# A change to a kernel

A Trainium2 kernel in raw Bass. Each change is traced through the code before it is run; then its result is given, and at the end why.

## The inputs

From the reference program:

~~~python
kernel_name = 'mk_flamingo_gated_d1_seqx_r4_7e499d'
~~~

The reference program's inputs, by name, type and shape:

~~~text
x: float32 [16, 128, 512]
ctx_2048: float32 [16, 128, 512]
g_xattn: float32 [1]
g_ffn: float32 [1]
L0_xattn_gamma: float32 []
L0_ffn_down_w: float32 [512, 256]
L0_ffn_down_b: float32 [256]
L0_ffn_up_w: float32 [256, 512]
L0_ffn_up_b: float32 [512]
L0_ffn_router_w: float32 [512, 8]
L0_ffn_router_b: float32 [8]
L0_ffn_shared_w1: float32 [256, 256]
L0_ffn_shared_b1: float32 [256]
L0_ffn_shared_w2: float32 [256, 256]
L0_ffn_shared_b2: float32 [256]
L0_ffn_core_w: float32 [512, 512]
L0_ffn_core_b: float32 [512]
L0_ffn_e0_w1: float32 [256, 256]
L0_ffn_e0_b1: float32 [256]
L0_ffn_e0_w2: float32 [256, 256]
L0_ffn_e0_b2: float32 [256]
L0_ffn_e1_w1: float32 [256, 512]
L0_ffn_e1_b1: float32 [512]
L0_ffn_e1_w2: float32 [512, 256]
L0_ffn_e1_b2: float32 [256]
L0_ffn_e2_w1: float32 [256, 768]
L0_ffn_e2_b1: float32 [768]
L0_ffn_e2_w2: float32 [768, 256]
L0_ffn_e2_b2: float32 [256]
L0_ffn_e3_w1: float32 [256, 1024]
L0_ffn_e3_b1: float32 [1024]
L0_ffn_e3_w2: float32 [1024, 256]
L0_ffn_e3_b2: float32 [256]
L0_ffn_e4_w1: float32 [256, 256]
L0_ffn_e4_b1: float32 [256]
L0_ffn_e4_w2: float32 [256, 256]
L0_ffn_e4_b2: float32 [256]
L0_ffn_e5_w1: float32 [256, 512]
L0_ffn_e5_b1: float32 [512]
L0_ffn_e5_w2: float32 [512, 256]
L0_ffn_e5_b2: float32 [256]
L0_ffn_e6_w1: float32 [256, 768]
L0_ffn_e6_b1: float32 [768]
L0_ffn_e6_w2: float32 [768, 256]
L0_ffn_e6_b2: float32 [256]
L0_ffn_e7_w1: float32 [256, 1024]
L0_ffn_e7_b1: float32 [1024]
L0_ffn_e7_w2: float32 [1024, 256]
L0_ffn_e7_b2: float32 [256]
~~~

## The kernel

This version passes the check below. Parts that the changes do not touch are left out, as marked.

~~~python
from contextlib import ExitStack
import numpy as np
import concourse.bass as bass
from concourse import mybir
F32 = mybir.dt.float32
F16 = mybir.dt.float16
U32 = mybir.dt.uint32
I32 = mybir.dt.int32
ALU = mybir.AluOpType
ACT = mybir.ActivationFunctionType
AX = mybir.AxisListType
P = 128
B, D, L = 16, 128, 512
NH, DH = 8, 16
QUADS = NH // 2
LB = L // P
SCALE = DH ** -0.5
EPS = 1e-5
HID = [256, 512, 768, 1024, 256, 512, 768, 1024]
E = len(HID)
LAT = 256
NT = sum(HID) // P
COST_LAMBDA = 1e-7
TILES = [h // P for h in HID] + [LAT // P]
FIRST = [sum(TILES[:e]) for e in range(E + 1)]
NTS = sum(TILES)
C_W1 = 0
C_W2 = C_W1 + NTS * LAT
C_DOWN = C_W2 + NTS * LAT
C_CORE = C_DOWN + LB * LAT
C_UP = C_CORE + LB * L
NCOL = C_UP + 2 * L
WCH = NCOL // B
PARTS = 3
K_QK = PARTS * DH
R_MAX = K_QK
HALF = 64
K_ID, K_M1, K_M2, K_ME, K_MO, K_PH, K_IOTA, K_COST, K_E = 0, 128, 256, 384, 385, 386, 388, 396, 428
NCONST = 460
G4 = 4
NG = B // G4
BLK = 256
ROWS = B * D
REGION = ROWS + BLK
DUMP = E * REGION
HALVES = [1 if t <= 4 else 2 for t in TILES[:E]]
HBASE = [sum(HALVES[:e]) for e in range(E)]
NJ = (2 * ROWS // BLK + E - 1) * 2 - HALVES.count(1)
# ... lines 49 to 51 left out
META = 16
ROW = 2 * LAT + 2 * META
class Tally:
    def __init__(self, sem, step=1):
        self.sem, self.step, self.value, self.at = sem, step, 0, {}
    def plan(self, *key, n=1):
        self.value += self.step * n
        self.at[key] = self.value
class Clock:
    def __init__(self, eng, period, setup, apart=False):
        self.eng, self.turn, self.period, self.setup = eng, None, period, setup
        self.apart = apart
    def wait(self, tally, *key, apart=False):
        if key not in tally.at:
            assert self.turn is None and key[0] < 0
            return
        v = tally.at[key]
        if self.turn is not None:
            later = (key[0] + self.period,) + key[1:]
            v = v + self.turn * (tally.at[later] - v)
            if apart or self.apart:
                v = self.eng.to_reg(v)
                self.eng.wait_ge(self.setup.sem, self.setup.value)
        self.eng.wait_ge(tally.sem, v)
    def index(self, n):
        return n if self.turn is None else n + self.turn * self.period
# ... lines 78 to 96 left out
def half_columns(b1):
    cols = []
    for e in range(E):
        for s in range(HALVES[e]):
            both = np.zeros((P, 8), np.float32)
            n = min(4, TILES[e] - 4 * s)
            both[:, :n] = b1[e][:, 4 * s:4 * s + n]
            both[:, 4:4 + n] = 1
            cols.append(both)
    return cols
def constants():
# ... lines 108 to 117 left out
    c[:, K_COST:K_COST + 4 * E] = np.tile(np.float32(COST_LAMBDA) * np.array([2 * LAT * h for h in HID], np.float32), 4)
# ... lines 119 to 130 left out
def program(nc, x, ctx_kv, gx, gf, gamma, wall, bcol, b2, rw, rb, upb, coreb, const, ones, out):
    x1s = nc.dram_tensor("x1_rows", [B, P, L], F32, kind="Internal").ap()
    us = nc.dram_tensor("u_rows", [B, P, L], F32, kind="Internal").ap()
    sq = nc.dram_tensor("q_scratch", [B, P, PARTS, L], F16, kind="Internal").ap()
    sk = nc.dram_tensor("k_scratch", [B, P, PARTS, L], F16, kind="Internal").ap()
    sd = nc.dram_tensor("den_scratch", [B, 2, NH, L], F32, kind="Internal").ap()
    with ExitStack() as whole:
        ps = lambda n, s, c: c.enter_context(nc.psum_tensor(n, s, F32))
        sb = lambda n, s, d=F32, c=whole: c.enter_context(nc.sbuf_tensor(n, s, d))
        sem = lambda n: whole.enter_context(nc.semaphore(n))
# ... lines 141 to 153 left out
            def both(name):
                def run(eng):
                    tail, rest = parts_b[name](eng)
                    parts_a[name](eng, tail)
                    rest()
                return run
# ... lines 160 to 164 left out
def attention(nc, c, keep, sb, ps, sem, x, ctx_kv, gx, gf, gamma, wall, const, ones, x1s, us, sq, sk, sd):
    cst, whi, wlo, gate = keep["cst"], keep["whi"], keep["wlo"], keep["gate"]
    ident = cst[:, K_ID:K_ID + P]
    A = lambda n, s, d=F32: sb(n, s, d, c)
# ... lines 169 to 172 left out
    def stacks(i):
        if i:
            A("gap", [P, 3, L])
        own = [A(f"{n}{i}", [P, 2, QUADS // 2, L], F16) for n in ("QS", "KS")]
        return own + [A(f"VT{i}", [P, LB, 2, QUADS, 32])]
# ... lines 178 to 182 left out
    QS, KS, VT = zip(*pair)
# ... lines 184 to 188 left out
    U = [A(f"U{g}", [P, L]) for g in range(2)]
# ... lines 190 to 197 left out
    ring = [ps(f"ring{i}", [P, L], c) for i in range(3)]
    pv = ps("pv", [P, L], c)
    T = lambda n, step=1: Tally(sem(n), step)
    t_cst, t_gates, t_one, t_vt, t_gate = T("a_cst", 16), T("a_gates", 16), T("a_ones", 16), T("a_vt"), T("a_gate")
# ... lines 202 to 209 left out
    t_max, t_dve, t_pool = T("dve_max"), T("dve_small"), T("pool")
    t_cst.plan("all")
    STEPS, BEHIND = 8, 7
# ... lines 213 to 233 left out
    WINDOWS = range(B + 2)
# ... lines 235 to 249 left out
    def dve_small(w):
        return ([(w + 1, "stats"), (w + 1, "aggr")] if w + 1 < B else []) + \
               ([(w - 2, "recip")] if 2 <= w < B else []) + \
               ([(w - 3, "xstats"), (w - 3, "xaggr")] if w >= 3 else []) + \
               ([(w - 2, "recip")] if B <= w < B + 2 else [])
# ... lines 255 to 293 left out
    def over_windows(eng, body, tail, apart=False):
        ck = Clock(eng, 2, t_cst, apart)
        for w in range(-1, 4):
            body(ck, w)
        with eng.Fori(0, (B - 6) // 2) as turn:
            ck.turn = turn
            body(ck, 4)
            body(ck, 5)
        ck.turn = None
        for w in range(B - 2, B + 2):
            tail.get(w, lambda: None)()
            body(ck, w)
    late = {}
    def sync(sp, tail):
        def stack(ck, b, g, side):
            scr, dst, stored = ((sq, QS[b % 2], t_sq), (sk, KS[b % 2], t_sk))[side]
            ck.wait(stored, b)
            ck.wait(t_ring, b - 2, "st", 4 * g + 3, 3)
            for a in range(2):
                src = scr[ck.index(b)].rearrange("(n a g d) r q -> g a (d r) n q", a=2, g=2, d=DH)[g, a]
                sp.dma_start(dst[HALF * a:HALF * a + K_QK, g, :, :], src).then_inc(t_stk[g][b % 2].sem, 16)
        def row_of_ones(i):
            for a in range(2):
                r = HALF * a + R_MAX
                sp.dma_start(KS[i][r:r + 1, :, :, :].rearrange("o g n q -> o (g n q)"), ones[:, 0:QUADS * L]).then_inc(t_one.sem, 16)
        def load_x(ck, b):
            ck.wait(t_pool, b - 2, "qf")
            sp.dma_start(xt[b % 2], x[ck.index(b)]).then_inc(t_x[b % 2].sem, 16)
        def load_ctx(ck, b):
            ck.wait(t_pool, b - 2, "kl")
            ck.wait(t_ring, b - 2, "vt", 1)
            sp.dma_start(ct[b % 2], ctx_kv[ck.index(b)]).then_inc(t_c[b % 2].sem, 16)
        def load_weights(ck, n):
            ck.wait(t_pool, n - 2, "wlo")
            sp.dma_start(wst[n % 2], wall[:, bass.ds(ck.index(n) * WCH, WCH)]).then_inc(t_wl[n % 2].sem, 16)
# ... lines 329 to 395 left out
        def last_x1():
            sp.wait_ge(t_pool.sem, t_pool.at[B - 1, "x1"])
            sp.dma_start(x1s[B - 1], ao[(B - 1) % 2][:, :]).then_inc(t_st.sem, 16)
        def last_u():
            sp.wait_ge(t_pool.sem, t_pool.at[B - 1, "u"])
            sp.dma_start(us[B - 1], un[:, :]).then_inc(t_us.sem, 16)
        late["sync"] = last_x1, last_u
        over_windows(sp, body, tail, apart=True)
    def tensor(pe, tail):
        pe.wait_ge(t_cst.sem, 16)
        def ring_free(ck, key):
            n = place[key] - 3
            if n >= 0:
                ck.wait(t_use, *ring_keys[n])
        def body(ck, w):
            if w < 0:
                return
            for kind, b, *rest in pe_jobs(w):
# ... lines 414 to 424 left out
                elif kind == "st":
                    s, j = rest
                    g, lb = s // 4, s % 4
                    if lb == 0 and j == 0:
                        ck.wait(t_m[g], b)
                        if b == 0 and g == 0:
                            pe.wait_ge(t_one.sem, 16 * 4)
                    key = (b, "st", s, j)
                    ring_free(ck, key)
# ... lines 434 to 452 left out
                elif kind == "m":
# ... lines 454 to 456 left out
                    ring_free(ck, key)
                    pe.transpose(ring[place[key] % 3][0:16, 0:P], mx[:, g, :, :].rearrange("p a k -> p (a k)"), ident).then_inc(t_ring.sem, 1)
                else:
                    a, = rest
# ... lines 461 to 469 left out
    def scalar(act, tail):
# ... lines 471 to 474 left out
        def max_row(ck, b, g):
            ck.wait(t_use, b, "m", g)
            act.dma_start(QS[b % 2][R_MAX:P:HALF, g, :, :].rearrange("a n q -> a (n q)"), mrow[g][:, :]).then_inc(t_m[g].sem, 16)
        def value_sums(ck, b, s):
            ck.wait(t_pv, b, s)
            ck.wait(t_pool, b - 1, "nb")
            ck.wait(t_ds, b - 1)
            act.copy(U[s // 4][:, :], pv[:, :]).then_inc(t_ev.sem, 1)
        def body(ck, w):
            if w < 0:
# ... lines 485 to 529 left out
    def vector(dve, tail):
        PLACED = {1: ("stats",), 2: ("aggr",), 5: ("recip",), 6: ("xstats",), 7: ("xaggr",)}
# ... lines 532 to 564 left out
        def last_stats():
            for what in ("xstats", "xaggr"):
                small(Clock(dve, 2, t_cst), B - 1, what)
# ... lines 568 to 642 left out
        def body(ck, w):
            for k in pool_jobs(w):
                tail.get(k, lambda: None)()
                job(ck, *k)
            if w < 0:
                pool.wait_ge(t_gate.sem, 1)
                pool.tensor_tensor(gate[:, 5:6], gate[:, 3:4], gate[:, 2:3], ALU.mult).then_inc(t_gate.sem, 1)
                pool.wait_ge(t_gate.sem, 2)
                pool.tensor_scalar(cme[:, 0:2], cst[:, K_ME:K_ME + 2], gate[:, 5:6], None, ALU.mult).then_inc(t_gate.sem, 1)
                pool.wait_ge(t_gate.sem, 3)
        def last_norm():
            for what in ("xnegm", "xveps", "xrstd", "u"):
                job(Clock(pool, 2, t_cst), B - 1, what)
        late["gpsimd"] = last_norm
        over_windows(pool, body, tail, apart=True)
    def free_stacks(eng):
        eng.wait_ge(t_ring.sem, t_ring.at[B - 2, "st", 7, 3])
    def free_scores(eng):
        eng.wait_ge(t_ring.sem, t_ring.at[B - 1, "st", 7, 3])
    def free_early(eng):
        eng.wait_ge(t_ring.sem, t_ring.at[B - 2, "st", 7, 3])
        eng.wait_ge(t_pv.sem, t_pv.at[B - 2, 7])
        eng.wait_ge(t_sq.sem, t_sq.value)
        eng.wait_ge(t_sk.sem, t_sk.value)
    def free_products(eng):
        eng.wait_ge(t_pv.sem, t_pv.value)
        eng.wait_ge(t_use.sem, t_use.value)
        eng.wait_ge(t_ev.sem, t_ev.value)
    def free_hosts(eng):
        eng.wait_ge(t_pool.sem, t_pool.at[B - 2, "wlo"])
        eng.wait_ge(t_ring.sem, t_ring.at[B - 1, "vt", 1])
    def free_weights(eng):
        eng.wait_ge(t_pool.sem, t_pool.at[B - 1, "wlo"])
    def free_last(eng):
        eng.wait_ge(t_st.sem, t_st.value)
        eng.wait_ge(t_us.sem, t_us.value)
    def free_sums(eng):
        eng.wait_ge(t_pool.sem, t_pool.at[B - 1, "nb"])
        eng.wait_ge(t_ds.sem, t_ds.value)
    def free_merged(eng):
        eng.wait_ge(t_pool.sem, t_pool.at[B - 1, "att"])
    def stored(eng, b):
        eng.wait_ge(t_st.sem, t_st.at[b,])
        eng.wait_ge(t_us.sem, t_us.at[b,])
    def scores_read(eng):
        eng.wait_ge(t_max.sem, t_max.value)
# ... lines 689 to 691 left out
def ffn(nc, c, keep, sb, ps, sem, ends, x1s, us, bcol, b2, rw, rb, upb, coreb, const, out):
    cst, whi, wlo, gate = keep["cst"], keep["whi"], keep["wlo"], keep["gate"]
    ident = cst[:, K_ID:K_ID + P]
    A = lambda n, s, d=F32: sb(n, s, d, c)
    X, XA, u = keep["X"], keep["XA"], keep["u"]
    gsc = nc.dram_tensor("g_rows", [DUMP + BLK, ROW // 2], F32, kind="Internal").ap()
    ysum = nc.dram_tensor("y_sums", [2 * (ROWS + BLK), LAT], F32, kind="Internal").ap()
    by_token = ysum.rearrange("(t p s) c -> p t s c", p=P, s=2)
    xbs = nc.dram_tensor("xb_rows", [B, P, L], F32, kind="Internal").ap()
    uh, ul = A("uh", [P, LB, L], F16), A("ul", [P, LB, L], F16)
# ... lines 702 to 711 left out
    Ga, Gb = A("Ga", [P, G4, E]), A("Gb", [P, G4, E])
    cs2, tabs, GT = A("cst2", [P, NCONST2]), A("tabs", [P, 8 * sum(HALVES)]), A("GT", [32, L])
    lower, everyone = cs2[:, K2_LT:K2_LT + P], cs2[:, K2_ONE:K2_ONE + P]
    rk, pk, slf = A("rk", [P, G4, E]), A("pk", [P, 2, G4, E]), A("slf", [P, NG, 2, G4])
    slots, gat = A("slots", [P, NG, 2, G4], U32), A("gat", [P, NG, 2, G4])
    nf, nz, ni, nb = A("nf", [P, E]), A("nz", [P, E], I32), A("ni", [P, E], I32), A("nb", [P, E], I32)
    hc = A("hc", [P, 4, 16])
    ro, wo, bo, eo = (A(n, [P, NJ], I32) for n in ("ro", "wo", "bo", "eo"))
    bcur = A("bcur", [P, 2, 8])
    meta = [A(f"meta{i}", [P, 2, META]) for i in range(4)]
    gcur, to = A("gcur", [P, 4, 2]), A("to", [P, 2, 2], U32)
    tmp = [v[:, :, :].rearrange("p k q -> p (k q)") for v in (uh, ul)]
    wide_, wide2 = (v.bitcast(F32)[:, 0:NJ * E].rearrange("p (j e) -> p j e", e=E) for v in tmp)
    tr = tmp[0].bitcast(F32)[:, NJ * E:NJ * (E + 3)].rearrange("p (n j) -> p n j", n=3)
    ti = tmp[1].bitcast(I32)[:, NJ * E:NJ * (E + 6)].rearrange("p (n j) -> p n j", n=6)
    sah_of = lambda r, i: sah[i] if i or r else lp[:, :].bitcast(F16)[:, 0:L]
    row_of = lambda r, i: rows[i] if i < 2 or r else firsts[i - 2]
# ... lines 729 to 732 left out
    XB = A("XB", [P, G4, L])
    ysb = [A(f"ysb{i}", [P, 2, LAT]) for i in range(2)]
    acc = A("acc", [P, B, LAT])
# ... lines 736 to 745 left out
    zrow = zs[:, :]
    halves = [acc[:, 8 * i:8 * i + 8, :].rearrange("p (t s) c -> p t (s c)", s=2) for i in range(2)]
    blank = flat(u)[:, 0:ROW].rearrange("p (a c) -> p a c", a=2)
    xl = [uf[:, k, :] for k in range(LB)] + [gf_[:, 0, :], gf_[:, 1, :], flat(gh).bitcast(F32), flat(gl).bitcast(F32)]
    xl += [XA[:, k, :] for k in range(G4)]
    oh, ol = ([flat(v)[:, i * 1024:(i + 1) * 1024].rearrange("p (k q) -> p k q", k=2) for i in range(2)] for v in (uh, ul))
    Y = [ps(f"Y{i}", [P, G4, LAT], c) for i in range(2)]
    EH = [ps(f"EH{i}", [P, 2, L], c) for i in range(2)]
    H = [EH[i // 2][:, i % 2, :] for i in range(4)]
    N = [Y[i // 2][:, 2 * (i % 2):2 * (i % 2) + 2, :].rearrange("p t q -> p (t q)") for i in range(4)]
    RT = [Y[1][:, 2 * i:2 * i + 2, :].rearrange("p t q -> p (t q)").bitcast(F16) for i in range(2)]
    EY = [Y[1][:, 2 * i:2 * i + 2, :] for i in range(2)]
    T = lambda n, step=1: Tally(sem(n), step)
    t_in, t_xs = T("f_in", 16), T("f_xb_out", 16)
    t_xx, t_uu = ([T(f"{n}{i}", 16) for i in range(2)] for n in ("f_x", "f_u"))
    t_in.plan("all", n=6)
    t_in2 = T("f_in2", 16)
    t_in2.plan("all", n=2)
    t_pe, t_act, t_dve, t_pool = T("f_pe"), T("f_act"), T("f_dve"), T("f_pool")
    t_sc = [T(f"scatter_out{i}", 16) for i in range(G4)]
    t_zr = T("zero_rows", 16)
    t_gt = [T(f"block_in{i}", 16) for i in range(4)]
    t_mt = [T(f"meta_in{i}", 16) for i in range(4)]
    t_ad = [T(f"y_added{i}", 16) for i in range(2)]
    t_as, t_dz = T("sums_out", 16), T("dump_zero", 16)
    t_al = [T(f"sums_in{g}", 16) for g in range(NG)]
    t_xl = [T(f"xb_in{i}", 16) for i in range(12)]
    t_o = T("f_out", 16)
    R_ = lambda names: [("r", n) for n in names]
    route_a = [f"max{t}" for t in range(G4)] + [f"idx{t}" for t in range(G4)] + ["ef", "m1", "m2", "ms", "cs", "ca"]
    route_p = ["psum", "prcp", "q2", "p2s", "dz"]
    route_b = ["rk", "p1", "p2", "sl", "su"]
    route_c = ["e1", "g1", "g2", "G1", "G2", "Gi", "G"]
    tables = ["nf", "nz", "ni", "nb", "H", "c1", "c2", "c3", "ex", "dx", "A", "M1", "r1", "M2", "r2", "pki", "D", "valid",
              "e", "h", "t", "f", "b", "sub", "ro0", "ro1", "ro2", "ro", "wo0", "wo", "bo0", "bo"]
    four = lambda name: [(name, k) for k in range(4)]
    def seq(engine, r):
        cur = lambda ops: [(r, *o) for o in ops if r < NG]
        old = lambda ops: [(r - 1, *o) for o in ops if r > 0]
        if r == 0:
            return [(0, *o) for o in {
                "pe": four("uT") + [("lg", 0), ("lt", 0), ("h", 0), ("h", 1), ("rk", 0)] + four("rt") + [("a", 0), ("a", 1), ("gt", 0)],
# ... lines 788 to 808 left out
    ENGINES = (("pe", t_pe), ("act", t_act), ("dve", t_dve), ("pool", t_pool))
    BODIES = range(NG)
# ... lines 811 to 829 left out
    ring = []
    for o in [o for r in BODIES for o in seq("pe", r) if o not in early]:
        if o[1] in ("uT", "lg", "lt", "h", "a", "gt", "core", "rk", "tot"):
            ring.append(o)
    place = {o: n for n, o in enumerate(ring)}
    bank = lambda *o: N[early[o]] if o in early else H[place[o] % 4]
    t_ah, t_sum = T("f_high"), T("f_sum")
    for j in range(NJ):
        t_gt[j % 4].plan(j)
        t_mt[j % 4].plan(j)
        t_ad[j % 2].plan(j, n=2)
        for n in range(2):
# ... lines 842 to 844 left out
            if n == 0 and j >= 1:
                t_dve.plan("E", j - 1, "y")
    t_dve.plan("E", NJ - 1, "y")
    for j in range(NJ + 1):
        if j < NJ:
            for n in range(2):
                t_pe.plan("E", j, "h", n)
        if j >= 1:
            t_pe.plan("E", j - 1, "y")
    t_bc, t_gc, t_to = T("f_bcur"), T("f_gcur"), T("f_to")
    for j in range(NJ):
        for t_ in (t_bc, t_gc, t_to):
            t_.plan(j)
    for r in range(NG):
        t_as.plan(r)
    C_ORDER = list(range(12, 16)) + list(range(12))
    C_GROUPS = [C_ORDER[4 * g:4 * g + 4] for g in range(NG)]
    C_STEPS = [("ot", 0, (0, 1))]
    for g in range(NG):
        C_STEPS += [("fin", g, (0, 1))] + ([("ot", g + 1, (0, 1))] if g + 1 < NG else []) + [("fin", g, (2, 3))]
    for i in range(G4):
        t_pe.plan(NG - 1, "core", i)
        t_dve.plan(NG - 1, "core", i)
    for kind, g, ns in C_STEPS:
        if kind == "ot":
            t_al[g].plan("C", g, n=2)
            for n in range(2):
                (t_pool if g else t_sum).plan("C", g, "sum", n)
        for n in ns:
            t_pe.plan("C", g, kind, n)
            t_dve.plan("C", g, "ol" if kind == "ot" else "fin", n)
            if kind == "ot":
                t_act.plan("C", g, "oh", n)
            else:
                t_o.plan("C", g, n)
    turned = lambda g, n: Y[0][:, 2 * n:2 * n + 2, :].rearrange("p t q -> p (t q)")
    where = {t: (xl[n], n) for n, t in enumerate(C_ORDER[4:])}
    for n, t in enumerate(C_ORDER[4:]):
        t_xl[n].plan(t)
    def summands(g, n):
        one, two = (halves[g % 2][:, :, k * LAT + n * P:k * LAT + (n + 1) * P] for k in range(2))
        return one, one, two
    t_z, t_zd, t_zp = T("f_z"), T("f_zd"), T("f_zp")
    def wait(eng, tally, *key):
        tally, key = moved.get((tally, key), (tally, key))
        if key in tally.at:
            eng.wait_ge(tally.sem, tally.at[key])
        else:
            assert key[0] in (-1, NG) or key[0] == "C" and key[1] < 0, key
    def sync(sp):
        def load_u(r):
            ends["stored"](sp, (r + 1) * G4 - 1)
            if r in (1, 3):
                wait(sp, t_pe, (0, 0, 0, 1)[r], "uT", LB - 1)
            elif r == 2:
                sp.wait_ge(t_z.sem, 4)
            sp.dma_start(ub[r][:, :, :], us[r * G4:(r + 1) * G4].rearrange("t p q -> p t q")).then_inc(t_uu[r % 2].sem, 16)
        def load_x(r):
            ends["stored"](sp, (r + 1) * G4 - 1)
            if r == 1:
                ends["products"](sp)
                for i in (2, 3):
                    wait(sp, t_sc[i], 0, i)
            if r >= 2:
                wait(sp, t_xs, r - 2)
            sp.dma_start(xb[r][:, :, :], x1s[r * G4:(r + 1) * G4].rearrange("t p q -> p t q")).then_inc(t_xx[r % 2].sem, 16)
        def in_15():
            ends["hosts"](sp)
            load_u(0)
            load_x(0)
        def in_16():
            load_u(1)
        def before_17():
            ends["scores_done"](sp)
            sp.dma_start(cs2[:, :], const[:, NCONST:NCONST + NCONST2]).then_inc(t_in2.sem, 16)
            sp.dma_start(tabs[:, :], bcol[:, NTS + 2:NTS + 2 + 8 * sum(HALVES)]).then_inc(t_in2.sem, 16)
        def tables_in():
            for dst, src in ((bc[:, :], bcol[:, 0:NTS + 2]), (b2s[:, :], b2), (rws[:, :, :], rw), (tb[:, :], upb.partition_broadcast(P)),
                             (lp[:, :], coreb.partition_broadcast(P)),
                             (rbb[:, :, :], rb.unsqueeze(0).broadcast_to([G4, E]).partition_broadcast(P))):
                sp.dma_start(dst, src).then_inc(t_in.sem, 16)
        def rest():
# ... lines 927 to 931 left out
            def sums(r):
                wait(sp, t_act, r, "acc", 1)
                sp.dma_start(by_token[:, G4 * r:G4 * r + G4, 0, :], acc[:, G4 * r:G4 * r + G4, :]).then_inc(t_as.sem, 16)
            blocks = lambda d: d.rearrange("(a p) c -> p a c", p=P)
            def fillers():
                wait(sp, t_dve, NG - 1, "r", "nz")
                for e in range(E):
                    v = sp.value_load(nz[0:1, e:e + 1], min_val=e * REGION, max_val=e * REGION + ROWS)
                    sp.dma_start(blocks(gsc[bass.ds(v, BLK), :]), blank).then_inc(t_zr.sem, 16)
            for r in range(NG - 1):
# ... lines 942 to 946 left out
                if r == 1:
                    sp.wait_ge(t_zd.sem, 9)
                    zeros = lambda n: zrow.unsqueeze(1).broadcast_to([P, n, LAT])
                    sp.dma_start(by_token[:, B:B + 2, 0, :], zeros(2)).then_inc(t_dz.sem, 16)
                    sp.dma_start(by_token[:, :, 1, :], zeros(B + 2)).then_inc(t_dz.sem, 16)
                for t in range(G4):
                    if r == 0 and t == 1:
# ... lines 954 to 964 left out
            def load(j):
                at = sp.value_load(ro[0:1, j:j + 1], min_val=0, max_val=DUMP)
                if j >= 4:
                    wait(sp, t_pe, "E", j - 4, "h", 1)
                sp.dma_start_transpose(gT[j % 4], gsc[bass.ds(at, BLK), 0:LAT].bitcast(F16)).then_inc(t_gt[j % 4].sem, 16)
                if j >= 4:
                    sp.wait_ge(t_gc.sem, t_gc.at[j - 4,])
                    sp.wait_ge(t_to.sem, t_to.at[j - 4,])
                sp.dma_start(meta[j % 4][:, :, :], blocks(gsc[bass.ds(at, BLK), LAT:LAT + META])).then_inc(t_mt[j % 4].sem, 16)
# ... lines 974 to 979 left out
            xloads = C_ORDER[4:12]
            for j in range(NJ - 3):
                load(j + 3)
                if j >= 3 and j % 3 == 0 and xloads:
                    t = xloads.pop(0)
                    sp.dma_start(where[t][0], xbs[t]).then_inc(t_xl[where[t][1]].sem, 16)
            assert not xloads
            wait(sp, t_pe, "E", NJ - 1, "h", 1)
            for t in C_ORDER[12:]:
                sp.dma_start(where[t][0], xbs[t]).then_inc(t_xl[where[t][1]].sem, 16)
            def load_sums(g, s):
                r = C_GROUPS[g][0] // G4
                sp.dma_start(halves[g % 2][:, :, s * LAT:(s + 1) * LAT], by_token[:, G4 * r:G4 * r + G4, s, :]).then_inc(t_al[g].sem, 16)
            for s in range(2):
                sp.wait_ge(t_ad[s].sem, t_ad[s].value)
                load_sums(0, s)
                load_sums(1, s)
            for g in range(2, NG):
                wait(sp, t_pe, "C", g - 2, "ot", 1)
                load_sums(g, 0)
                load_sums(g, 1)
            for g in range(NG):
                for i, t in enumerate(C_GROUPS[g]):
                    wait(sp, t_dve, "C", g, "fin", i)
                    sp.dma_start(out[t], XB[:, t - 12, :] if t >= 12 else where[t][0]).then_inc(t_o.sem, 16)
            sp.wait_ge(t_o.sem, t_o.value)
        return {"tables": tables_in, (B - 1, "column"): in_15, (B, "loads"): in_16, B + 1: before_17}, rest
    def tensor(pe):
        def three(dst, wc, mh, ml, first, last, swap=False, skip=False):
            for n, (a, b) in enumerate(((whi, mh), (wlo, mh), (whi, ml))):
                l, r = (b, a[:, wc]) if swap else (a[:, wc], b)
                m = pe.matmul(dst, l, r, start=first and n == 0, stop=last and n == 2, skip_group_check=skip)
            return m
        def bias_products(lo, hi):
            for n in range(lo, hi, 4):
                for k, (g_, w_, q) in enumerate((g_, w_, q) for g_, w_ in ((gbh, whi), (gbl, whi), (gbh, wlo)) for q in range(4)):
                    wc = slice(C_W2 + (n + q) * LAT, C_W2 + (n + q + 1) * LAT)
                    m = pe.matmul(Y[0][32 * q:32 * q + 32, 0, :], g_[:, n + q, :], w_[:, wc],
                                  start=(n == 0 and k < 4), stop=(n == NT - 4 and k >= 8))
            return m
        def bank_free(o):
            if place[o] >= 4:
                read_out(*ring[place[o] - 4])
        def read_out(q, name, i):
            if True:
                if name == "lt":
                    wait(pe, t_dve, q, "r", "lred")
                elif name == "core":
                    wait(pe, t_dve, q, "core", i)
                elif name in ("rk", "tot"):
                    wait(pe, t_dve, q, "r", "rk" if name == "rk" else "nf")
                elif name == "uT":
                    wait(pe, t_act, q, "uh", i)
                else:
                    wait(pe, t_act, q, name, i)
        def do(r, name, i):
# ... lines 1036 to 1042 left out
            if name == "uT":
                if i == 0:
                    wait(pe, t_uu[r % 2], r)
                for t in range(G4):
                    m = pe.transpose(dst[:, t * P:t * P + P], ub[r][:, t, i * P:i * P + P], ident)
            elif name == "lg":
                for k in range(LB):
                    wait(pe, t_act, r, "uT", k)
                    m = pe.matmul(dst[32 * k:32 * k + 32, :], rws[:, k, :], uf[:, k, :], start=True, stop=True)
            elif name == "lt":
                wait(pe, t_act, r, "lg", 0)
                for t in range(G4):
                    m = pe.transpose(dst[:, t * P:t * P + P], lp[:, t * P:t * P + P], ident)
            elif name == "h":
                for k in range(LB):
# ... lines 1058 to 1070 left out
            elif name == "rt":
# ... lines 1072 to 1076 left out
                elif r >= 1:
                    wait(pe, t_act, r - 1, "row", i + 2)
                for n, g_ in enumerate((gh, gl)):
                    for k in range(2):
                        c0 = (2 * n + k) * P
# ... lines 1082 to 1117 left out
        def core(r, i, dst):
            for k in range(LB):
                if i == 0:
                    wait(pe, t_act, r, "guh", k)
                    wait(pe, t_dve, r, "gul", k)
                c0, cols = C_CORE + k * L, slice(i * P, i * P + P)
                m = three(dst, slice(c0, c0 + L), guh[:, k, cols], gul[:, k, cols], k == 0, k == LB - 1, swap=True)
            return m
# ... lines 1126 to 1158 left out
        def rows_0(lo, hi):
            if lo == 0:
                ends["scores"](pe)
            for k in range(lo, hi):
                do(0, "uT", k)
        def logits_0():
            pe.wait_ge(t_in.sem, t_in.value)
            do(0, "lg", 0)
        def rest():
# ... lines 1168 to 1171 left out
            for o in seq("pe", 0):
                if o in early:
                    continue
                if o[1] == "rk":
                    pe.wait_ge(t_in2.sem, t_in2.value)
# ... lines 1177 to 1185 left out
                    do(*o)
            wait(pe, t_dve, NG - 1, "r", "wo")
            at = {}
            for j in range(NJ + 1):
                if j < NJ:
                    at[j] = pe.value_load(wo[0:1, j:j + 1], min_val=0, max_val=(NT - 4) * LAT)
                    hidden(j, at[j])
                if j >= 1:
                    output(j - 1, at[j - 1])
            for n in range(2):
                wait(pe, t_act, "E", NJ - 1, n)
                wait(pe, t_act, "E", NJ - 2, n)
            for i in range(G4):
                core(NG - 1, i, H[i]).then_inc(t_pe.sem, 1)
            for kind, g, ns in C_STEPS:
                if kind == "ot":
                    for n in range(2):
                        wait(pe, t_pool if g else t_sum, "C", g, "sum", n)
                        if g >= 1:
                            wait(pe, t_dve, "C", g - 1, "ol", n)
                        for i in range(G4):
                            m = pe.transpose(turned(g, n)[:, i * P:i * P + P], halves[g % 2][:, i, n * P:n * P + P], ident)
                        m.then_inc(t_pe.sem, 1)
                    continue
                for i in ns:
                    if g >= 1:
                        wait(pe, t_dve, "C", g - 1, "fin", i)
                    else:
                        wait(pe, t_dve, NG - 1, "core", i)
                    for k in range(2):
                        if i == 0:
                            wait(pe, t_dve, "C", g, "ol", k)
                        c0, cols = C_UP + k * L, slice(i * P, i * P + P)
                        m = three(H[i], slice(c0, c0 + L), oh[g % 2][:, k, cols], ol[g % 2][:, k, cols], k == 0, k == 1, swap=True)
                    m.then_inc(t_pe.sem, 1)
        places = {(B - 1, "pv", 0): lambda: rows_0(0, 2), (B - 1, "pv", 1): lambda: rows_0(2, LB), (B - 1, "pv", 3): logits_0,
                  (B - 1, "pv", 5): lambda: do(0, "lt", 0), (B - 1, "pv", 6): lambda: do(0, "h", 0)}
        return places, rest
    def scalar(act):
        def do(r, name, i):
            if (r, name, i) in place or (r, name, i) in early:
                src = bank(r, name, i)
                wait(act, t_pe, r, name, i)
            if name == "uT":
                wait(act, t_act, r - 1, "guh", i)
                wait(act, t_dve, r - 1, "gul", i)
                m = act.copy(uf[:, i, :], src)
            elif name == "uh":
                wait(act, t_pe, r - 1, "h", 1)
                m = act.copy(uh[:, i, :], bank(r, "uT", i))
            elif name == "lg":
                wait(act, t_pe, r - 1, "lt", 0)
                m = act.copy(lp[:, :], src)
            elif name == "h":
                wait(act, t_pool, r - 1, "gh", i)
# ... lines 1241 to 1252 left out
            elif name == "guh":
                wait(act, t_act, r, "gu", i)
                wait(act, t_pe, r - 1, "core", G4 - 1)
                m = act.copy(guh[:, i, :], uf[:, i, :])
            elif name == "row":
                wait(act, t_pe, r, "rt", i)
                wait(act, t_sc[i], r - 1, i)
                if r == 1 and i == 2:
                    ends["last"](act)
                m = act.copy(row_of(r, i)[:, 0:2 * LAT], RT[i % 2][:, 0:2 * LAT])
            elif name == "pexp":
                wait(act, t_dve, r, "r", "lcl")
# ... lines 1265 to 1274 left out
            elif name == "gt":
                wait(act, t_pe, r - 1, "y", 1)
                m = act.copy(GT[:, :], src[0:32, :])
            elif name == "acc":
                wait(act, t_pe, r, "y", 1)
# ... lines 1280 to 1282 left out
                if r == 0 and i == 1:
                    ends["merged"](act)
                m = act.copy(acc[:, G4 * r + 2 * i:G4 * r + 2 * i + 2, :], Y[0][:, 2 * i:2 * i + 2, :])
            m.then_inc(t_act.sem, 1)
        def columns(j):
            v = act.value_load(bo[0:1, j:j + 1], min_val=0, max_val=8 * (sum(HALVES) - 1))
            if j >= 2:
                wait(act, t_act, "E", j - 2, 1)
            act.copy(bcur[:, j % 2, :], tabs[:, bass.ds(v, 8)]).then_inc(t_bc.sem, 1)
        def gates(j):
            v = act.value_load(eo[0:1, j:j + 1], min_val=0, max_val=E - 1)
            wait(act, t_mt[j % 4], j)
            if j >= 4:
                wait(act, t_dve, "E", j - 4, "y")
            act.copy(gcur[:, j % 4, :].unsqueeze(2), meta[j % 4][:, :, bass.ds(v, 1)]).then_inc(t_gc.sem, 1)
        def rest():
            do(0, "e2", 0)
            ends["products"](act)
            for r in BODIES:
                for o in seq("act", r):
                    if r == 0 and o[1] in ("pexp", "e2"):
                        continue
                    if o == (0, "a", 0):
                        ends["sums"](act)
                    do(*o)
                    if o == (0, "guh", 3):
                        act.wait_ge(t_z.sem, 4)
                        act.copy(zs[:, :], Y[0][:, 0, :]).then_inc(t_z.sem, 1)
                    elif o == (0, "a", 1):
                        act.wait_ge(t_z.sem, 6)
                        act.copy(Z[:, :], Y[0][:, 2, :]).then_inc(t_z.sem, 1)
            wait(act, t_dve, NG - 1, "r", "bo")
            act.wait_ge(t_in2.sem, t_in2.value)
            act.wait_ge(t_xs.sem, t_xs.value)
            columns(0)
            for j in range(NJ):
                for n in range(2):
                    wait(act, t_pe, "E", j, "h", n)
# ... lines 1321 to 1323 left out
                    wait(act, t_bc, j)
                    for s in range(2):
                        tile = 2 * n + s
                        m = act.activation(af[j % 2][:, tile, :], EH[j % 2][:, n, s * BLK:(s + 1) * BLK], ACT.Gelu,
                                           bias=bcur[:, j % 2, tile:tile + 1], scale=bcur[:, j % 2, 4 + tile:5 + tile])
                    m.then_inc(t_act.sem, 1)
                    if j >= 2:
                        wait(act, t_pe, "E", j - 2, "y")
                    wait(act, t_act, "E", j, n)
                    act.copy(ah[j % 2][:, 2 * n:2 * n + 2, :], af[j % 2][:, 2 * n:2 * n + 2, :]).then_inc(t_ah.sem, 1)
                    if n == 0 and j + 1 < NJ:
                        columns(j + 1)
                    elif n == 1:
                        gates(j)
            for kind, g, ns in C_STEPS:
                for n in (ns if kind == "ot" else ()):
                    wait(act, t_pe, "C", g, "ot", n)
                    if g >= 2:
                        wait(act, t_pe, "C", g - 2, "fin", G4 - 1)
                    act.copy(oh[g % 2][:, n, :], turned(g, n)).then_inc(t_act.sem, 1)
        def biases():
            act.wait_ge(t_in.sem, t_in.value)
            act.activation(gb[:, :], bc[:, 0:NT], ACT.Gelu).then_inc(t_z.sem, 1)
        def exponents_0():
            ends["early"](act)
            do(0, "pexp", 1)
        return {"biases": biases, (B, "sums"): exponents_0}, rest
    def vector(dve):
        wide = lambda v: v.unsqueeze(2).broadcast_to([P, G4, E])
        R = lambda n: red[:, n, :]
        iota = cst[:, K_IOTA:K_IOTA + E].unsqueeze(1).broadcast_to([P, G4, E])
        per_j = lambda v: v.unsqueeze(1).broadcast_to([P, NJ, E])
        jota = cs2[:, K2_J:K2_J + NJ]
        k2 = lambda n: cs2[:, n:n + E]
        def route(r, what):
# ... lines 1359 to 1369 left out
            if what == "lsub":
                own("lmx")
                return dve.tensor_tensor(lg[:, :, :], lg[:, :, :], wide(R(0)), ALU.subtract)
            if what == "lcl":
                own("lsub")
# ... lines 1375 to 1548 left out
        def do(r, name, i):
            if name == "uf":
                wait(dve, t_pe, 0, "uT", i)
                m = dve.tensor_copy(uf[:, i, :], bank(0, "uT", i))
            elif name == "lpc":
                dve.wait_ge(t_zp.sem, 1)
                wait(dve, t_pe, 0, "lg", 0)
                m = dve.tensor_copy(lp[:, :], bank(0, "lg", 0))
            elif name == "ul":
                wait(dve, t_act, r, "uT", i)
                wait(dve, t_act, r, "uh", i)
                wait(dve, t_pe, r - 1, "h", 1)
                m = dve.tensor_tensor(ul[:, i, :], uf[:, i, :], uh[:, i, :], ALU.subtract)
            elif name == "gl":
                wait(dve, t_act, r, "h", i)
                wait(dve, t_pool, r, "gh", i)
                m = dve.tensor_tensor(gl[:, i, :], gf_[:, i, :], gh[:, i, :], ALU.subtract)
            elif name == "gul":
                wait(dve, t_act, r, "guh", i)
                m = dve.tensor_tensor(gul[:, i, :], uf[:, i, :], guh[:, i, :], ALU.subtract)
            elif name == "sal":
                wait(dve, t_pool, r, "sah", i)
                m = dve.scalar_tensor_tensor(out=sal[i], in0=sa[i], scalar=0.1, in1=sah_of(r, i),
                                             op0=ALU.mult, op1=ALU.subtract)
            elif name == "meta":
                if r == 1 and i == 2:
                    ends["last"](dve)
                wait(dve, t_dve, r, "r", "G")
                wait(dve, t_dve, r, "r", "Gi")
                wait(dve, t_sc[i], r - 1, i)
                m = dve.tensor_copy(row_of(r, i).bitcast(F32)[:, LAT:LAT + META], Gp[:, i, 0:META])
            elif name == "core":
                wait(dve, t_pe, r, "core", i)
                wait(dve, t_pool, r, "xb", i)
                src = bank(r, "core", i) if (r, "core", i) in place else H[i]
                m = dve.scalar_tensor_tensor(out=xb[r][:, i, :], in0=src, scalar=gate[:, 4:5],
                                             in1=xb[r][:, i, :], op0=ALU.mult, op1=ALU.add)
            elif name == "r":
                m = route(r, i)
            m.then_inc(t_dve.sem, 1)
        def constant_terms():
            dve.wait_ge(t_z.sem, 1)
            for e in range(E):
                n = slice(FIRST[e], FIRST[e] + TILES[e])
                m = dve.tensor_copy(gbh[:, n, e], gb[:, n])
            m.then_inc(t_z.sem, 1)
            dve.wait_ge(t_z.sem, 2)
            for e in range(E):
                n = slice(FIRST[e], FIRST[e] + TILES[e])
                m = dve.tensor_tensor(gbl[:, n, e], gb[:, n], gbh[:, n, e], ALU.subtract)
            m.then_inc(t_z.sem, 1)
        ops_0 = seq("dve", 0)
        upto = lambda o: ops_0.index(o) + 1
        def set_up():
# ... lines 1603 to 1609 left out
            dve.tensor_tensor(rbb[:, :, :], rbb[:, :, :], cst[:, K_COST:K_COST + G4 * E].rearrange("p (t e) -> p t e", t=G4),
                              ALU.subtract).then_inc(t_zd.sem, 1)
            dve.memset(Gp[:, :, :], 0.0).then_inc(t_zd.sem, 1)
            dve.wait_ge(t_zd.sem, 4)
            dve.memset(Gp[:, :, E:E + 1], 1.0).then_inc(t_zd.sem, 1)
            dve.tensor_copy(ident16, ident).then_inc(t_zd.sem, 1)
            dve.memset(carry[:, 0, :], 0.0).then_inc(t_zd.sem, 1)
            dve.wait_ge(t_zd.sem, 7)
            do(0, "lpc", 0)
        def select_0():
            for o in ops_0[LB + 1:upto((0, "r", "dz"))]:
                do(*o)
        def low_0():
            constant_terms()
            for o in ops_0[upto((0, "r", "dz")):upto((0, "gl", 1))]:
                do(*o)
        def rest():
# ... lines 1627 to 1630 left out
            for r in BODIES:
# ... lines 1632 to 1639 left out
                for o in (ops_0[upto((0, "gl", 1)):] if r == 0 else seq("dve", r)):
                    if o == (0, "sal", 0):
                        ends["late"]["vector"]()
                    do(*o)
            for j in range(NJ + 1):
                if j < NJ:
                    for n in range(2):
                        wait(dve, t_ah, "E", j, n)
                        if j >= 2:
                            wait(dve, t_pe, "E", j - 2, "y")
                        dve.tensor_tensor(al[j % 2][:, 2 * n:2 * n + 2, :], af[j % 2][:, 2 * n:2 * n + 2, :],
                                          ah[j % 2][:, 2 * n:2 * n + 2, :], ALU.subtract).then_inc(t_dve.sem, 1)
                        if n == 0 and j >= 1:
                            collect(j - 1)
                else:
                    collect(j - 1)
            for i in range(G4):
                do(NG - 1, "core", i)
            for kind, g, ns in C_STEPS:
                if kind == "ot":
                    if g == 0:
                        wait(dve, t_al[g], "C", g)
                        for n in ns:
                            dve.tensor_tensor(*summands(g, n), ALU.add).then_inc(t_sum.sem, 1)
                    for n in ns:
                        wait(dve, t_act, "C", g, "oh", n)
                        if g >= 2:
                            wait(dve, t_pe, "C", g - 2, "fin", G4 - 1)
                        dve.tensor_tensor(ol[g % 2][:, n, :], turned(g, n), oh[g % 2][:, n, :], ALU.subtract).then_inc(t_dve.sem, 1)
                    continue
                for i in ns:
                    t = C_GROUPS[g][i]
                    wait(dve, t_pe, "C", g, "fin", i)
                    dst = XB[:, t - 12, :] if t >= 12 else where[t][0]
                    if t < 12:
                        wait(dve, t_xl[where[t][1]], t)
                    dve.scalar_tensor_tensor(out=dst, in0=H[i], scalar=gate[:, 4:5], in1=dst,
                                             op0=ALU.mult, op1=ALU.add).then_inc(t_dve.sem, 1)
        def collect(j):
            wait(dve, t_mt[j % 4], j)
            if j >= 2:
                wait(dve, t_ad[j % 2], j - 2)
            dve.tensor_scalar(to[:, j % 2, :], meta[j % 4][:, :, META - 1], float(j % 2), None, ALU.add).then_inc(t_to.sem, 1)
            wait(dve, t_pe, "E", j, "y")
            dve.wait_ge(t_gc.sem, t_gc.at[j,])
            dve.tensor_tensor(ysb[j % 2][:, :, :], EY[j % 2], gcur[:, j % 4, :].unsqueeze(2).broadcast_to([P, 2, LAT]),
                              ALU.mult).then_inc(t_dve.sem, 1)
        return {(B - 2, "recip"): set_up, (B - 2, "xstats"): select_0, (B - 1, "recip"): low_0}, rest
    def gpsimd(pool):
        cast = lambda dst, src, by=1.0: pool.tensor_scalar(dst, src, by, 1.0, ALU.mult, ALU.mult)
        def do(r, name, i):
            if name == "sc":
                wait(pool, t_dve, r, "meta", i)
                wait(pool, t_act, r, "row", i)
                wait(pool, t_dve, r, "r", "su")
                for k in range(2):
                    pool.indirect_dma_start(out=gsc[:, :], out_offset=bass.IndirectOffsetOnAxis(ap=slots[:, r, k, i:i + 1], axis=0),
                                            in_=row_of(r, i).bitcast(F32), in_offset=None).then_inc(t_sc[i].sem, 16)
                return
            if name == "uhp":
                wait(pool, t_dve, 0, "uf", i)
                m = cast(uh[:, i, :], uf[:, i, :])
            elif name == "gh":
                wait(pool, t_act, r, "h", i)
                wait(pool, t_pe, r - 1, "rt", G4 - 1)
                m = cast(gh[:, i, :], gf_[:, i, :])
            elif name == "xb":
                wait(pool, t_xx[r % 2], r)
                if r == 0 and i == 0:
                    pool.wait_ge(t_zp.sem, 2)
                m = pool.tensor_tensor(xb[r][:, i, :], xb[r][:, i, :], tb[:, :], ALU.add)
            m.then_inc(t_pool.sem, 1)
        ops_0 = seq("pool", 0)
        def some(*names):
            def run():
                for o in ops_0:
                    if o[1:] in names or o[1] in names:
                        if o == (0, "uhp", 0):
                            ends["stacks"](pool)
                        elif o == (0, "gh", 0):
                            ends["early"](pool)
                        do(*o)
            return run
        def output_bias():
            pool.wait_ge(t_in.sem, t_in.value)
            pool.tensor_tensor(tb[:, :], tb[:, :], lp[:, :], ALU.add).then_inc(t_zp.sem, 1)
            pool.wait_ge(t_zp.sem, 1)
            pool.tensor_scalar(tb[:, :], tb[:, :], gate[:, 4:5], 1.0, ALU.mult, ALU.mult).then_inc(t_zp.sem, 1)
        def rest():
# ... lines 1729 to 1734 left out
            def add(j):
                wait(pool, t_dve, "E", j, "y")
                pool.wait_ge(t_to.sem, t_to.at[j,])
                if j >= 2:
                    wait(pool, t_ad[j % 2], j - 2)
                elif j == 0:
                    pool.wait_ge(t_as.sem, t_as.value)
                    pool.wait_ge(t_dz.sem, 32)
                for a in range(2):
                    pool.indirect_dma_start(out=ysum[:, :], out_offset=bass.IndirectOffsetOnAxis(ap=to[:, j % 2, a:a + 1], axis=0),
                                            in_=ysb[j % 2][:, a, :], in_offset=None, compute_op=ALU.add).then_inc(t_ad[j % 2].sem, 16)
            for j in range(NJ):
                add(j)
            for g in range(1, NG):
                wait(pool, t_al[g], "C", g)
                for n in range(2):
                    pool.tensor_tensor(*summands(g, n), ALU.add).then_inc(t_pool.sem, 1)
        return {(0, "whi"): output_bias, (B - 3, "xnegm"): some(("uhp", 0), ("uhp", 1)),
                (B - 2, "att"): some(("uhp", 2), ("uhp", 3), "xb"), (B - 2, "xnegm"): some("gh")}, rest
    return {"sync": sync, "tensor": tensor, "scalar": scalar, "vector": vector, "gpsimd": gpsimd}
def kernel(**inputs):
# ... lines 1756 to 1766 left out
    args = {n: nc.dram_tensor(f"in_{n}", a.shape, mybir.dt.from_np(a.dtype), kind="ExternalInput").ap()
            for n, a in data.items()}
    out = nc.dram_tensor("out_0", (B, D, L), F32, kind="ExternalOutput").ap()
# ... lines 1770 to 1773 left out
~~~

## The check

Each version is built for the chip and then run in the instruction-level simulator with its race detector on. The run must end, and the outputs must be finite and agree with the reference within bounds. A version can fail by a data race, a semaphore race, a deadlock, NaN or inf, wrong values, a read of memory that it has not written, or a refusal by the build. The simulator fills memory that was never written with NaN and refuses most reads of bytes that still belong to an earlier tile.

## Change 1, to the kernel above

~~~diff
--- before.py
+++ after.py
@@ -769,6 +769,7 @@
     t_ad = [T(f"y_added{i}", 16) for i in range(2)]
     t_as, t_dz = T("sums_out", 16), T("dump_zero", 16)
     t_al = [T(f"sums_in{g}", 16) for g in range(NG)]
+    t_one = [T(f"row_sums_in{i}", 16) for i in range(G4)]
     t_xl = [T(f"xb_in{i}", 16) for i in range(12)]
     t_o = T("f_out", 16)
     R_ = lambda names: [("r", n) for n in names]
@@ -859,17 +860,25 @@
         t_as.plan(r)
     C_ORDER = list(range(12, 16)) + list(range(12))
     C_GROUPS = [C_ORDER[4 * g:4 * g + 4] for g in range(NG)]
-    C_STEPS = [("ot", 0, (0, 1))]
+    C_STEPS = [("first", 0, range(G4))]
     for g in range(NG):
         C_STEPS += [("fin", g, (0, 1))] + ([("ot", g + 1, (0, 1))] if g + 1 < NG else []) + [("fin", g, (2, 3))]
     for i in range(G4):
         t_pe.plan(NG - 1, "core", i)
         t_dve.plan(NG - 1, "core", i)
     for kind, g, ns in C_STEPS:
+        if kind == "first":
+            for i in ns:
+                t_one[i].plan("C", i)
+                t_sum.plan("C", g, "sum", i)
+                t_pe.plan("C", g, "ot", i)
+                t_act.plan("C", g, "oh", i)
+                t_dve.plan("C", g, "ol", i)
+            continue
         if kind == "ot":
             t_al[g].plan("C", g, n=2)
             for n in range(2):
-                (t_pool if g else t_sum).plan("C", g, "sum", n)
+                t_pool.plan("C", g, "sum", n)
         for n in ns:
             t_pe.plan("C", g, kind, n)
             t_dve.plan("C", g, "ol" if kind == "ot" else "fin", n)
@@ -878,6 +887,8 @@
             else:
                 t_o.plan("C", g, n)
     turned = lambda g, n: Y[0][:, 2 * n:2 * n + 2, :].rearrange("p t q -> p (t q)")
+    token = lambda i: Y[i // 2][:, 2 * (i % 2), :].rearrange("p (n q) -> p n q", n=2)
+    own_cols = lambda v, i: v[0][:, :, i * P:(i + 1) * P]
     where = {t: (xl[n], n) for n, t in enumerate(C_ORDER[4:])}
     for n, t in enumerate(C_ORDER[4:]):
         t_xl[n].plan(t)
@@ -992,7 +1003,9 @@
                 sp.dma_start(halves[g % 2][:, :, s * LAT:(s + 1) * LAT], by_token[:, G4 * r:G4 * r + G4, s, :]).then_inc(t_al[g].sem, 16)
             for s in range(2):
                 sp.wait_ge(t_ad[s].sem, t_ad[s].value)
-                load_sums(0, s)
+            for i, t in enumerate(C_GROUPS[0]):
+                sp.dma_start(halves[0][:, i, :].rearrange("p (s c) -> p s c", s=2), by_token[:, t, :, :]).then_inc(t_one[i].sem, 16)
+            for s in range(2):
                 load_sums(1, s)
             for g in range(2, NG):
                 wait(sp, t_pe, "C", g - 2, "ot", 1)
@@ -1198,11 +1211,19 @@
             for i in range(G4):
                 core(NG - 1, i, H[i]).then_inc(t_pe.sem, 1)
             for kind, g, ns in C_STEPS:
+                if kind == "first":
+                    for i in ns:
+                        wait(pe, t_sum, "C", g, "sum", i)
+                        if i >= 2:
+                            wait(pe, t_dve, "E", NJ - 4 + i, "y")
+                        for n in range(2):
+                            m = pe.transpose(token(i)[:, n, :], halves[0][:, i, n * P:n * P + P], ident)
+                        m.then_inc(t_pe.sem, 1)
+                    continue
                 if kind == "ot":
                     for n in range(2):
-                        wait(pe, t_pool if g else t_sum, "C", g, "sum", n)
-                        if g >= 1:
-                            wait(pe, t_dve, "C", g - 1, "ol", n)
+                        wait(pe, t_pool, "C", g, "sum", n)
+                        wait(pe, t_dve, "C", g - 1, "ol", n)
                         for i in range(G4):
                             m = pe.transpose(turned(g, n)[:, i * P:i * P + P], halves[g % 2][:, i, n * P:n * P + P], ident)
                         m.then_inc(t_pe.sem, 1)
@@ -1213,7 +1234,9 @@
                     else:
                         wait(pe, t_dve, NG - 1, "core", i)
                     for k in range(2):
-                        if i == 0:
+                        if g == 0 and k == 0:
+                            wait(pe, t_dve, "C", g, "ol", i)
+                        elif g >= 1 and i == 0:
                             wait(pe, t_dve, "C", g, "ol", k)
                         c0, cols = C_UP + k * L, slice(i * P, i * P + P)
                         m = three(H[i], slice(c0, c0 + L), oh[g % 2][:, k, cols], ol[g % 2][:, k, cols], k == 0, k == 1, swap=True)
@@ -1336,6 +1359,9 @@
                     elif n == 1:
                         gates(j)
             for kind, g, ns in C_STEPS:
+                for i in (ns if kind == "first" else ()):
+                    wait(act, t_pe, "C", g, "ot", i)
+                    act.copy(own_cols(oh, i), token(i)).then_inc(t_act.sem, 1)
                 for n in (ns if kind == "ot" else ()):
                     wait(act, t_pe, "C", g, "ot", n)
                     if g >= 2:
@@ -1655,12 +1681,20 @@
                     collect(j - 1)
             for i in range(G4):
                 do(NG - 1, "core", i)
+            def token_sum(i):
+                wait(dve, t_one[i], "C", i)
+                one, two = (halves[0][:, i, k * LAT:(k + 1) * LAT] for k in range(2))
+                dve.tensor_tensor(one, one, two, ALU.add).then_inc(t_sum.sem, 1)
             for kind, g, ns in C_STEPS:
+                if kind == "first":
+                    token_sum(0)
+                    for i in ns:
+                        if i + 1 < G4:
+                            token_sum(i + 1)
+                        wait(dve, t_act, "C", g, "oh", i)
+                        dve.tensor_tensor(own_cols(ol, i), token(i), own_cols(oh, i), ALU.subtract).then_inc(t_dve.sem, 1)
+                    continue
                 if kind == "ot":
-                    if g == 0:
-                        wait(dve, t_al[g], "C", g)
-                        for n in ns:
-                            dve.tensor_tensor(*summands(g, n), ALU.add).then_inc(t_sum.sem, 1)
                     for n in ns:
                         wait(dve, t_act, "C", g, "oh", n)
                         if g >= 2:
~~~

### Trace

1. Diff hunks in order.
- Semaphores: new list `t_one` of G4 = 4 tallies, step 16, `row_sums_in0..3`.
- Plans: `C_STEPS` opens with `("first", 0, range(G4))` instead of `("ot", 0, (0, 1))`. Group 0 now plans four each of `t_sum`, `t_pe "ot"`, `t_act "oh"` and `t_dve "ol"`. `t_al[0]` gets no plan.
- Views: `token(i)` in PSUM `Y`, `own_cols(v, i)` in `oh[0]`/`ol[0]`.
- sync: group 0 is loaded by four per-token DMAs into `halves[0][:, i, :]`; group 1 is loaded after them.
- tensor: four transpose pairs into `token(i)`; changed `ol` waits in "ot" and "fin".
- scalar: four copies `own_cols(oh, i)` from `token(i)`.
- vector: `token_sum(i)` on `halves[0]`, then four `ol` subtractions; the old group 0 sums are removed.

2. Constants. `TILES[:E]` is 2,4,6,8,2,4,6,8, so `HALVES` is 1,1,2,2,1,1,2,2 with four ones. ROWS = 2048, so NJ = (16 + 7) * 2 - 4 = 42. `C_GROUPS[0]` is tokens 12 to 15, and NG = 4.

3. Semaphore plans against emission. `t_pe`: core 0..3, then four "ot", then fin 0,1, ot of group 1. The tensor loop emits `core(NG - 1, ...)` four times, then one increment per token (`m.then_inc` after the n loop), which is the same order. `t_act`: four "oh" after the E loop, one copy each. `t_dve`: core 0..3, then four "ol"; `token_sum` increments `t_sum`, not `t_dve`. `t_pool`: its plans are now for g = 1..3 only, and the pool loop runs `range(1, NG)`. The counts agree. `wait(dve, t_one[i], "C", i)` finds key ("C", i) with value 16, one DMA per semaphore.

4. Are the shapes right? `halves[0]` is `acc[:, 0:8, :]` seen as [128, 4, 512]. `halves[0][:, i, :]` split with s=2 is [128, 2, 256], and `by_token[:, t, :, :]` is [128, 2, 256], partition first. Token 12+i goes to row i, the place `load_sums(0, s)` gave it with r = 3. `token(i)` is 256 fp32 columns seen as [128, 2, 128]; `own_cols(oh, i)` is `oh[0][:, :, 128i:128i+128]`, also [128, 2, 128]. Column block n of token i lands at `oh[0][:, n, cols]`, which "fin" reads with k = n. Shapes and meaning match.

5. PSUM banks. `Y[i]` is [128, 4, 256] fp32, 4 KiB per partition or two banks. Token 0 lies in the first bank of Y[0], token 1 in its second, tokens 2 and 3 in the two banks of Y[1]. Do tokens 2 and 3 overwrite an expert product not yet collected? `EY[j % 2]` is the matching bank of Y[1]. For i = 2 the wait is `"E", 40, "y"`, the last even j; for i = 3 it is 41, the last odd j. Those are the `collect` reads of `EY[0]` and `EY[1]`. Closed by `wait(pe, t_dve, "E", NJ - 4 + i, "y")`.

6. Can ScalarE and VectorE meet on one bank? The Trainium skill (PSUM) says two engines on one bank and quadrant collide even when both only read. The `ol` subtraction waits `t_act "oh", i`, which follows the ScalarE copy; that copy waits for `t_pe "ot", i`. PE's next token is in another bank. Group 1's `turned(1, n)` takes bank n of Y[0] after `wait(pe, t_dve, "C", g - 1, "ol", n)`, and `ol` n for group 0 is token n, the occupant of that bank. No meeting.

7. "fin" of group 0: i = 0 waits `ol` 0 at k = 0, i = 1 waits `ol` 1, and so on to 3. Each `ol` follows its `oh` and covers both k blocks, so the operands of `three` are written. For g ≥ 1 the i == 0 branch waits `ol` k = 0, 1 as planned. `H[i]` is free by `wait(pe, t_dve, NG - 1, "core", i)`.

8. Deadlock? VectorE runs core 0..3, token_sum 0, token_sum 1, then waits `oh` 0. PE needs only sum 0 for token 0; ScalarE needs only ot 0. For the last trip, i = 3, no further sum is called. sync's four token DMAs need only `t_ad`, which comes from the pool's adds. No cycle.

9. Reads of `ysum`: the token DMA reads both s columns. The waits on `t_ad[0]` and `t_ad[1]` totals both stand before the first token DMA, so all scatter-adds have landed. The `acc` bytes were stored out under `t_as`, which the pool waited for before add 0; that order reaches sync through `t_ad`.

10. Who next writes `halves[0]`? In sync, after the group 1 loads:
`for g in range(2, NG): wait(sp, t_pe, "C", g - 2, "ot", 1)` then `load_sums(g, 0)` and `load_sums(g, 1)`.
At g = 2 the destination is `halves[0][:, :, s * LAT:(s + 1) * LAT]`, all four rows i = 0..3. The wait is for ("C", 0, "ot", 1). In the old plan that key was the second and last transpose set of group 0: n = 1, covering all tokens. In the new plan the same key is the second of four, token 1 alone. If base is the `t_pe` value after core 3, the wait is for base + 2, whereas token 3 reaches base + 4.

11. Does anything else order rows 2 and 3? At base + 2, PE still has to run
`pe.transpose(token(i)[:, n, :], halves[0][:, i, n * P:n * P + P], ident)` for i = 2, 3, each after `t_sum` i. VectorE still has `token_sum(2)` and `token_sum(3)` possible, reading and rewriting `halves[0][:, i, :]`. ot 1 implies token_sum 0 and 1 only. The `t_one[2]` and `t_one[3]` DMAs may also be in flight: sync never waits on them, and nothing in ot 0 or ot 1 needs them. The Trainium skill on DMA states that two DMAs on the same queue are not ordered in their writes, so issue order gives nothing here. Thus `load_sums(2, 0)` writes the first 256 columns of rows 2 and 3 while their sums, transposes and even first loads are unordered with it; `load_sums(2, 1)` does so for the second 256 columns against the sums.

12. Could the `moved` table rescue the wait? Its definition is in left-out lines; the printed `wait` replaces a key only if listed there. Nothing printed lists ("C", 0, "ot", 1), and the diff leaves that part alone. At g = 3 the wait is ("C", 1, "ot", 1), still the last of group 1's two, so `halves[1]` is sound. `oh[0]`/`ol[0]` reuse at g = 2 waits for fin 3 of group 0, also sound.

13. Weighing. Banks, shapes, counts and waits on the compute engines hold. The fault is sync's unchanged reuse wait, whose key now means half of group 0. Actual timing may let the DMA land after token 3's transpose, so values might survive, but no semaphore orders the accesses, and the race detector is on. The forecast is a data race on `halves[0]` (`acc`) between the group 2 load and the work on tokens 14 and 15.

Verdict before the run: it fails with a data race (chance of passing: 6 in 100).

### Result

The version failed with a data race.

~~~text
RaceCondition: Single-core race (core 0)
WRITE(acc) without proper synchronization with prior op WRITE(acc) that updates row_sums_in2 to 16, but this WRITE only waited on row_sums_in2 >= 0. Both are SDMA packets (numbered per (queue, engine) ring, over the whole run, in the order their producers registered them): prior is packets on HWDGE queue of SP (qSPDynamicHW) engines 0,1,2,3,4,5,6,7,8,9,10,11,12,13,14,15 (#517 on engine 0); current is packets on HWDGE queue of SP (qSPDynamicHW) engines 0,1,2,3,4,5,6,7,8,9,10,11,12,13,14,15 (#521 on engine 0): same ring (engine 0), but no packet from #517 up to (not including) #521 carries DMB o [cut]
Prior Instruction I-1862 :  SP DMACopy out=[dt.float32@acc_set+1024:[[4096, 128], [1, 512]]] in=[dt.float32@y_sums_set+917504:[[512, 128], [1, 512]]] queue=qSPDynamicHW mode=Copy oob_is_err=True cce_op=AluOpType.bypass single_packet=False ant_dge_precooked=True  update:S[row_sums_in2]+=16
Current Instruction I-1867 :  SP DMACopy wait:S[f_pe]>=217 out=[dt.float32@acc_set:[[4096, 128], [512, 4], [1, 256]]] in=[dt.float32@y_sums_set+262144:[[512, 128], [65536, 4], [1, 256]]] queue=qSPDynamicHW mode=Copy oob_is_err=True cce_op=AluOpType.bypass single_packet=False ant_dge_precooked=True  update:S[sums_in2]+=16
~~~

## Trying a fix

Step 10 found this. The current instruction I-1867 waits for `f_pe` >= 217, base + 2 with base 215; token 3 reaches 219. Prior I-1862, at `acc` +1024, is row 2, counted by `row_sums_in2`. The message is cut after "DMB o". The group 2 load must wait for `"ot"` 3.

~~~diff
--- before.py
+++ after.py
@@ -1009,5 +1009,5 @@
                 load_sums(1, s)
             for g in range(2, NG):
-                wait(sp, t_pe, "C", g - 2, "ot", 1)
+                wait(sp, t_pe, "C", g - 2, "ot", G4 - 1 if g == 2 else 1)
                 load_sums(g, 0)
                 load_sums(g, 1)
~~~

At 219 PE has finished token 3. Its transposes waited for `t_sum` 0 to 3, and each sum waited for its own `t_one`, so loads, sums and reads of all four rows precede the group 2 load. Group 3 keeps its last key, `"ot"` 1 of group 1. No count or space changes, and `"ot"` 3 needs only work issued earlier, so no cycle arises. The remaining risk is a second fault that the first race hid. Chance of passing: 93 in 100.

The patched version passed the check.

The run confirms that ot 3 orders the group 2 loads in the simulator; the patched version was not run on a chip. The patch cures the fault and keeps the per-token loads, sums and transposes. It gives up only an early reload of `halves[0]`, which each load writes in all four rows. The printed lines show no other place to mend: at g = 3 the key is still group 1's last.

## Why change 1 failed

A wait that guards the reuse of a buffer has to reach the last access of the old contents. In the kernel before the change, `("C", 0, "ot", 1)` closed the last transpose set of group 0 and covered all four tokens. The Trainium skill (DMA) states that sharing a queue does not order two DMAs' writes; a wait on the first one's completion semaphore does, here reached through `t_sum` and `t_pe`. A chip may be harmed too: group 2 data could land before the load, sum or transpose of tokens 2 and 3. No run on a chip tested whether values come out wrong.

The trace in hindsight. Steps 10 and 11 decided it, and both hold. Step 12 left `moved` open because its definition is left out; the message shows a wait on `f_pe` that does not cover the load of row 2, and changing the key alone let the version pass, which fits no replacement. The base of 215 was read back from 217, since part of the `t_pe` plan is left out; it is not an independent count. The message names two loads; the sums and transposes of tokens 2 and 3 that step 11 adds rest on the code, and the same wait in the patched version orders them. Its pass supports steps 3 to 9 in the simulator.

To carry over. When a change splits a group's work into more keyed increments, recheck every unchanged wait on those keys, above all the buffer-reuse wait on the DMA queue: an index that meant the last step may now mean an early one.
